# A change to a kernel

A Trainium2 kernel in raw Bass. Each change is traced through the code before it is run; then its result is given, and at the end why.

## The inputs

From the reference program:

~~~python
kernel_name = 'mk_lm_tower_d1_tok_ids1024_r4_1207b3'
~~~

The reference program's inputs, by name, type and shape:

~~~text
x: int32 [2, 2048]
L0_tok_A: float32 [50257, 64]
L0_tok_B: float32 [64, 256]
L0_attn_Wq: float32 [256, 256]
L0_attn_bq: float32 [256]
L0_attn_Wk: float32 [256, 256]
L0_attn_bk: float32 [256]
L0_attn_Wv: float32 [256, 256]
L0_attn_bv: float32 [256]
L0_attn_Wo: float32 [256, 256]
L0_attn_bo: float32 [256]
L0_ffn_Wr: float32 [48, 256]
L0_ffn_W1: float32 [48, 4, 256, 256]
L0_ffn_b1: float32 [48, 4, 256]
L0_ffn_W2: float32 [48, 4, 256, 64]
L0_ffn_b2: float32 [48, 4, 64]
~~~

## The kernel

This version passes the check below. Parts that the changes do not touch are left out, as marked.

~~~python
from contextlib import ExitStack
import concourse.bass as bass
from concourse import mybir
P = 128
F32 = mybir.dt.float32
BF16 = mybir.dt.bfloat16
I32 = mybir.dt.int32
U32 = mybir.dt.uint32
ALU = mybir.AluOpType
ACT = mybir.ActivationFunctionType
AX = mybir.AxisListType
LN_EPS = 1e-5
LOWEST = -3.0e38
def wait_from_first(eng, sem, count):
    if isinstance(count, int) and count <= 0:
        return
    eng.wait_ge(sem, count)
def tower_kernel(nc, ids, A, B, WqT, WkT, WvT, WoT, bqkv, bo, WrT, W1, b1T, W2, b2, out):
    RANK, E = B.shape
    NX, _, EW = W1.shape
    T = ids.shape[0] * ids.shape[1]
    NB, S = 2, T // 2
    NT = T // P
    H, D = 16, E // 16
    NH2 = E // P
    CH = 512
    TC = CH // P
    NC = T // CH
    QT = S // P
    SUB = 4
    MID = EW // (NH2 * SUB)
    MH = MID // P
    KO = E // SUB
    CAP = int(1.5 * T / NX)
    SCALE = 1.0 / float(D) ** 0.5
    G = CH // 8
    assert CAP == P and NB * NX <= P and NC % 2 == 0 and G == 64 and 8 * D == P and H == D
    h_dram = nc.dram_tensor("h_dram", [T, E], F32).ap()
    qkv_dram = nc.dram_tensor("qkv_dram", [NC, 3, E, CH], F32).ap()
    xn_dram = nc.dram_tensor("xn_dram", [T, E], F32).ap()
    ctx = ExitStack()
    with ctx:
        def sb(name, shape, dt=F32):
            return ctx.enter_context(nc.sbuf_tensor(name, shape, dt))
        def sem(name):
            return ctx.enter_context(nc.semaphore(name))
        big = sb("big", [P, 4 * P * G])
        q_bd = [big[:, n * P * G:(n + 1) * P * G].rearrange("p (m g) -> p m g", g=G) for n in (0, 1)]
        v_bd = [big[:, n * P * G:(n + 1) * P * G].rearrange("p (m g) -> p m g", g=G) for n in (2, 3)]
# ... lines 50 to 53 left out
        k_op = sb("k_op", [P, 2, H, G])
        y_t = sb("y_t", [P, NH2, NB, H, P])
        work = sb("work", [P, 5760])
        ident = sb("ident", [P, P])
# ... lines 58 to 69 stand in the diff
        rstd = sb("rstd", [P, 2])
        rows_sb = sb("rows_sb", [P, 2 * TC, RANK])
        def carve(base, at, n):
            return base[:, at:at + n], at + n
        at = 0
        wqkv_sb, at = carve(work, at, 3 * NH2 * E)
        wqkv_sb = wqkv_sb.rearrange("p (w h e) -> p w h e", w=3, h=NH2)
        xnT, at = carve(work, at, 2 * NH2 * CH)
        xnT = xnT.rearrange("p (k h t) -> p k h t", k=2, h=NH2)
        rowsT, at = carve(work, at, P)
        h_sb, at = carve(work, at, 2 * E)
        h_sb = h_sb.rearrange("p (k e) -> p k e", k=2)
        xn, at = carve(work, at, 2 * E)
        xn = xn.rearrange("p (k e) -> p k e", k=2)
        prob = sb("prob", [P, G, H])
        prob_t = sb("prob_t", [P, G * H])
        row_max = sb("row_max", [P, G])
        row_sum = sb("row_sum", [P, G])
        qkv_sb, at = carve(work, at, 2 * CH)
# ... lines 89 to 104 stand in the diff
        y_flat = y_t[:, :, :, :, :].rearrange("p w b h r -> p (w b h r)")
        at = 0
        top, at = carve(y_flat, at, CAP)
        top_at, at = carve(y_flat, at, CAP)
        top_atf, at = carve(y_flat, at, CAP)
        topT, at = carve(y_flat, at, P)
# ... lines 111 to 116 stand in the diff
        sel_mask, at = carve(y_flat, at, NX)
        sel_v, at = carve(y_flat, at, NX)
        sel_max, at = carve(y_flat, at, NX)
        sel_w, at = carve(y_flat, at, NX)
        sel_if, at = carve(y_flat, at, NX)
        sel_rden, at = carve(y_flat, at, NX)
        rev_if, at = carve(y_flat, at, NX)
        tok_idx, at = carve(y_flat, at, NX)
        tok_idx = tok_idx.bitcast(I32)
        at = 0
        xg, at = carve(work, at, 4 * E)
        xg = xg.rearrange("p (k e) -> p k e", k=4)
        xgT, at = carve(work, at, 2 * E)
        xgT = xgT.rearrange("p (k e) -> p k e", k=2)
        act, at = carve(work, at, 2 * SUB * MH * P)
        act = act.rearrange("p (k s t) -> p k s t", k=2, t=P)
        y_sb, at = carve(work, at, 4 * E)
        y_sb = y_sb.rearrange("p (k e) -> p k e", k=4)
        assert at <= 5760
        bank = [ctx.enter_context(nc.psum_tensor(f"bank{i}", [P, CH], F32)) for i in range(4)]
        sc_ps = ctx.enter_context(nc.psum_tensor("sc_ps", [P, 2, CH], F32))
        pt_ps = ctx.enter_context(nc.psum_tensor("pt_ps", [P, 2, CH], F32))
# ... lines 139 to 144 stand in the diff
        s_rowsT = sem("s_rowsT")
# ... lines 146 to 152 stand in the diff
        s_rstd = sem("s_rstd")
        s_xn = sem("s_xn")
        s_xT = sem("s_xT")
        s_xT_sb = sem("s_xT_sb")
# ... lines 157 to 163 stand in the diff
        s_exp = sem("s_exp")
        s_sum = sem("s_sum")
# ... lines 166 to 168 left out
        s_pt_sb = sem("s_pt_sb")
        s_pv = sem("s_pv")
# ... lines 171 to 178 stand in the diff
        t_mv = sem("t_mv")
        t_std = sem("t_std")
        t_rstd = sem("t_rstd")
        t_xn = sem("t_xn")
        t_xn_st = [sem(f"t_xn_st{k}") for k in range(2)]
        t_xT = sem("t_xT")
# ... lines 185 to 190 stand in the diff
        c_T_sb = sem("c_T_sb")
        c_rev = sem("c_rev")
# ... lines 193 to 203 left out
        e_y = sem("e_y")
        e_yb = sem("e_yb")
# ... lines 206 to 213 stand in the diff
            eng.dma_start(w_slot[s][:, EW:WN], W2[bass.ds(e, 1), :, :].rearrange("a p n -> (a p) n")).then_inc(e_w[s], 16)
        def embed_chunks(eng, step):
            for c in range(4):
                step(c, c % 2, True, c >= 1, c >= 2)
            with eng.Fori(2, NC // 2) as i:
                for u in range(2):
                    step(2 * i + u, u, True, True, True)
            step(NC, 0, False, True, True)
            step(NC + 1, 1, False, False, True)
# ... lines 223 to 299 stand in the diff
                new = sp.snap(e + WS)
                sp.wait_ge(e_y, e + 1)
# ... lines 302 to 314 left out
        def _(pool):
            pool.memset(ident[:, :], 0.0).then_inc(s_id, 1)
            pool.memset(eps[:, :], LN_EPS).then_inc(s_const, 1)
# ... lines 318 to 320 left out
            for n in range(2):
                pool.memset(v_bd[n][:, :, :], 0.0).then_inc(s_zero, 1)
            pool.wait_ge(s_ids, 16)
            for t in range(NT):
                k = t % (2 * TC)
                if t >= 2 * TC:
                    pool.wait_ge(s_rowsT, (t - 2 * TC) // 2 + 1)
                pool.indirect_dma_start(out=rows_sb[:, k, :], out_offset=None, in_=A,
# ... lines 329 to 346 stand in the diff
            pool.wait_ge(s_id, 3)
            pool.affine_select(out=flip[:, :], in_=flip[:, :], compare_op=ALU.not_equal, fill=1.0,
                               base=1 - P, pattern=[[1, P]], channel_multiplier=1).then_inc(s_const, 1)
            pool.affine_select(out=first_row[:, :], in_=first_row[:, :], compare_op=ALU.not_equal, fill=1.0,
# ... lines 351 to 358 stand in the diff
                pool.indirect_dma_start(out=xg[:, e % 4, :], out_offset=None, in_=xn_dram,
                                        in_offset=bass.IndirectOffsetOnAxis(ap=tok_idx[:, e:e + 1], axis=0)
                                        ).then_inc(e_xg[e % 4], 16)
            def add_out(e):
# ... lines 363 to 365 left out
                pool.indirect_dma_start(out=out, out_offset=bass.IndirectOffsetOnAxis(ap=tok_idx[:, e:e + 1], axis=0),
                                        in_=y_sb[:, e % 4, :], in_offset=None, compute_op=ALU.add).then_inc(e_out, 16)
# ... lines 368 to 370 left out
                if e >= 2:
                    add_out(e - 2)
# ... lines 373 to 400 stand in the diff
                    last = pe.matmul(bank[2 + n % 2][:, :], wqkv_sb[:, n // 2, h, f:f + P], xnT[:, cp, h, :],
# ... lines 402 to 486 stand in the diff
            pe.wait_ge(s_const, 5)
            pe.wait_ge(c_T_sb, 2)
            pe.matmul(bank[2][:, 0:NX], flip[:, :], topT[:, 64:64 + NX], start=True, stop=True)
            pe.matmul(bank[2][:, 64:64 + NX], flip[:, :], topiT[:, 64:64 + NX], start=True, stop=True)
            pe.matmul(bank[2][:, 128:128 + NX], first_row[:, :], topT[:, 0:NX], start=True, stop=True)
# ... lines 492 to 494 left out
            pe.matmul(bank[3][:, 0:NX], ones[:, :], sel_w[:, :], start=True, stop=True).then_inc(c_sum, 1)
# ... lines 496 to 515 left out
            def down(e, k, s):
# ... lines 517 to 523 left out
                last.then_inc(e_y, 1)
# ... lines 525 to 531 left out
            with pe.Fori(1, NX // WS) as i:
                for s in range(WS):
                    expert(WS * i + s, s, i + 1)
            down(NX - 1, 1, WS - 1)
# ... lines 536 to 554 stand in the diff
                sc.wait_ge(s_qkv, 6 * c + n + 1)
                if not (isinstance(c, int) and c == 0 and n < 2):
                    sc.wait_ge(s_qkv_st[k], 16 * (3 * c + n // 2))
                src, dst = bank[2 + k][:, :], qkv_sb[:, k, :]
                if n // 2 == 2:
                    src = src.rearrange("p (g u) -> p g u", u=8)
                    dst = dst.rearrange("p (u g) -> p g u", u=8)
                sc.activation(dst, src, ACT.Identity, bias=bqkv_sb[:, n:n + 1]).then_inc(s_qkv_sb, 1)
            def exponentials(c):
                sc.wait_ge(s_sub, c + 1)
                sc.activation(prob[:, :, :], prob[:, :, :], ACT.Exp, scale=SCALE).then_inc(s_exp, 1)
            def prob_t_copy(c):
                sc.wait_ge(s_pt, c + 1)
                wait_from_first(sc, s_pv, c)
# ... lines 569 to 628 stand in the diff
                    if half == 0:
                        wait_from_first(sc, e_y, e - 1)
                    for q in range(4):
                        n = 4 * half + q
                        last = sc.activation(act[:, k, n, :], h_bank[2 * k + half][:, q * P:(q + 1) * P], ACT.Gelu,
                                             bias=b1_sb[:, bass.ds(e * SUB * MH + n, 1)])
                    last.then_inc(e_act, 1)
            for e in range(2):
                gelus(e, e)
            with sc.Fori(1, NX // 2) as i:
                for k in range(2):
# ... lines 640 to 667 stand in the diff
                dve.tensor_reduce(row_max[:, :], scores_v, axis=AX.X, op=ALU.max).then_inc(s_max, 1)
                dve.wait_ge(s_max, c + 1)
                wait_from_first(dve, s_pt, c)
                dve.tensor_tensor(prob[:, :, :], scores_v, row_max[:, :].unsqueeze(2).to_broadcast([P, G, H]),
                                  ALU.subtract).then_inc(s_sub, 1)
            def probabilities(c):
                dve.wait_ge(s_exp, c + 1)
                dve.tensor_reduce(row_sum[:, :], prob[:, :, :], axis=AX.X, op=ALU.add).then_inc(s_sum, 1)
                dve.wait_ge(s_sum, c + 1)
                dve.reciprocal(row_sum[:, :], row_sum[:, :]).then_inc(s_rsum, 1)
                dve.wait_ge(s_rsum, c + 1)
# ... lines 679 to 716 stand in the diff
            def link(ins):
# ... lines 718 to 722 left out
            for n in range(steps):
                eight = top[0:LP, 8 * n:8 * n + 8]
                dve.max(eight, logits[0:LP, :]).then_inc(c_max, 1)
                dve.wait_ge(c_max, n + 1)
                dve.max_index(top_u[0:LP, 8 * n:8 * n + 8], eight, logits[0:LP, :]).then_inc(c_rep, 1)
                dve.match_replace(logits[0:LP, :], eight, logits[0:LP, :], LOWEST).then_inc(c_rep, 1)
# ... lines 729 to 773 left out
def kernel(x, L0_tok_A, L0_tok_B, L0_attn_Wq, L0_attn_bq, L0_attn_Wk, L0_attn_bk, L0_attn_Wv, L0_attn_bv,
# ... lines 775 to 780 left out
    x, A, B = np.asarray(x), np.asarray(L0_tok_A), np.asarray(L0_tok_B)
    E = B.shape[1]
    W1, W2 = np.asarray(L0_ffn_W1), np.asarray(L0_ffn_W2)
    NX, SUB, _, MID = W1.shape
# ... lines 785 to 804 left out
~~~

## The check

Each version is built for the chip and then run in the instruction-level simulator with its race detector on. The run must end, and the outputs must be finite and agree with the reference within bounds. A version can fail by a data race, a semaphore race, a deadlock, NaN or inf, wrong values, a read of memory that it has not written, or a refusal by the build. The simulator fills memory that was never written with NaN and refuses most reads of bytes that still belong to an earlier tile. The race detector takes semaphore waits and drains, with what follows from them, as order. Queue order serves between TensorE's matmuls and transposes, except in the row-tile case below; on another engine it does not order a compute instruction's write after an earlier compute instruction's read, whatever the distance. It also counts as data races, when nothing orders them, two engines on one PSUM bank and 32-partition quadrant, reads included; two matmuls from different row tiles of one tiling mode into one bank and quadrant; and two Pool instructions in which different Q7 cores both read or both write the same 16 partitions, the cores being counted from each operand's start partition. A wait on an engine's compute instruction covers its earlier compute instructions. Most reads of SBUF or PSUM bytes last written under another tensor's name are refused, padding included.

## Change 1, to the kernel above

~~~diff
--- before.py
+++ after.py
@@ -58,12 +58,11 @@
         eps = sb("eps", [P, 1])
         pad = sb("pad", [P, 2])
         ids_sb = sb("ids_sb", [P, NT], I32)
-        b_sb = sb("b_sb", [2 * RANK, E])
+        b_sb = sb("b_sb", [P, 2 * E])
         bqkv_sb = sb("bqkv_sb", [P, 3 * NH2])
         bo_sb = sb("bo_sb", [P, E])
         wo_sb = sb("wo_sb", [P, NH2, E])
         wr_sb = sb("wr_sb", [P, NH2, NX])
-        b1_sb = sb("b1_sb", [P, NX * SUB * MH])
         bn6 = sb("bn6", [P, 2, 6])
         mean_var = sb("mean_var", [P, 2, 2])
         std = sb("std", [P, 2])
@@ -89,16 +88,13 @@
         qkv_sb = qkv_sb.rearrange("p (k t) -> p k t", k=2)
         assert at <= 5760
         at = 0
-        res_sb, at = carve(work, at, 2 * E)
-        res_sb = res_sb.rearrange("p (k e) -> p k e", k=2)
-        h2_sb, at = carve(work, at, 2 * E)
-        h2_sb = h2_sb.rearrange("p (k e) -> p k e", k=2)
-        xn2, at = carve(work, at, 2 * E)
-        xn2 = xn2.rearrange("p (k e) -> p k e", k=2)
-        att_sb, at = carve(work, at, 2 * E)
-        att_sb = att_sb.rearrange("p (k h r) -> p k h r", k=2, h=NH2)
+        res_sb, at = carve(work, at, 4 * E)
+        h2_sb, at = carve(work, at, 4 * E)
+        xn2, at = carve(work, at, 4 * E)
+        res_sb, h2_sb, xn2 = (v.rearrange("p (k n e) -> p k n e", k=2, n=2) for v in (res_sb, h2_sb, xn2))
         xn2T, at = carve(work, at, 2 * E)
-        xn2T = xn2T.rearrange("p (k e) -> p k e", k=2)
+        xn2T = xn2T.rearrange("p (h t) -> p h t", h=NH2)
+        att_sb = prob[:, :, :].rearrange("p g h -> p (g h)").rearrange("p (k h n r) -> p k h n r", k=2, h=NH2, n=2)
         logits, at = carve(work, at, S)
         LP = 64 + NX
         assert at <= 5760
@@ -111,6 +107,7 @@
         topiT, at = carve(y_flat, at, P)
         b2_sb, at = carve(y_flat, at, WB * E)
         b2_sb = b2_sb.rearrange("p (k e) -> p k e", k=WB)
+        b1_sb, at = carve(y_flat, at, NX * SUB * MH)
         flip, at = carve(y_flat, at, P)
         first_row, at = carve(y_flat, at, P)
         ones, at = carve(y_flat, at, P)
@@ -139,6 +136,7 @@
         s_const = sem("s_const")
         s_id = sem("s_id")
         s_zero = sem("s_zero")
+        s_bzero = sem("s_bzero")
         s_ids = sem("s_ids")
         s_w = sem("s_w")
         s_rows = [sem(f"s_rows{k}") for k in range(8)]
@@ -146,7 +144,7 @@
         s_rowsT_sb = sem("s_rowsT_sb")
         s_h = sem("s_h")
         s_h_sb = sem("s_h_sb")
-        s_h_st = [sem(f"s_h_st{k}") for k in range(2)]
+        s_h_st = sem("s_h_st")
         s_bn = sem("s_bn")
         s_mv = sem("s_mv")
         s_std = sem("s_std")
@@ -157,7 +155,8 @@
         s_qkv = sem("s_qkv")
         s_qkv_sb = sem("s_qkv_sb")
         s_qkv_st = [sem(f"s_qkv_st{k}") for k in range(2)]
-        s_ops = [sem(f"s_ops{k}") for k in range(2)]
+        s_qk = [sem(f"s_qk{k}") for k in range(2)]
+        s_v = [sem(f"s_v{k}") for k in range(2)]
         s_sc = sem("s_sc")
         s_max = sem("s_max")
         s_sub = sem("s_sub")
@@ -171,8 +170,8 @@
         s_y = sem("s_y")
         t_att = sem("t_att")
         t_res = [sem(f"t_res{k}") for k in range(2)]
+        t_res_b = sem("t_res_b")
         t_o = sem("t_o")
-        t_add = sem("t_add")
         t_h2 = sem("t_h2")
         t_h2_st = [sem(f"t_h2_st{k}") for k in range(2)]
         t_bn = sem("t_bn")
@@ -185,6 +184,7 @@
         t_xT_sb = sem("t_xT_sb")
         t_lg = sem("t_lg")
         t_lg_sb = sem("t_lg_sb")
+        s_b1 = sem("s_b1")
         c_fill = sem("c_fill")
         c_top = sem("c_top")
         c_T = sem("c_T")
@@ -206,8 +206,6 @@
         e_y_sb = sem("e_y_sb")
         e_out = sem("e_out")
         block = ctx.enter_context(nc.Block())
-        PROJ = ((0,), (1, 2), (3, 4), (5,))
-        OPS = 16 * 24
         prob_f = prob[:, :, :].rearrange("p g h -> p (g h)")
         def load_weights(eng, e, s):
             eng.dma_start(w_slot[s][:, 0:EW], W1[bass.ds(e, 1), :, :].rearrange("a p n -> (a p) n")).then_inc(e_w[s], 16)
@@ -223,77 +221,92 @@
         @block.sync
         def _(sp):
             sp.dma_start(ids_sb[:, :], ids).then_inc(s_ids, 16)
-            for k in range(2):
-                sp.dma_start(b_sb[k * RANK:(k + 1) * RANK, :], B).then_inc(s_w, 16)
+            sp.wait_ge(s_bzero, 1)
+            for k in range(2):
+                sp.dma_start(b_sb[k * RANK:(k + 1) * RANK, k * E:(k + 1) * E], B).then_inc(s_w, 16)
             for n, w in enumerate((WqT, WkT, WvT)):
                 sp.dma_start(wqkv_sb[:, n, :, :], w.rearrange("(h p) e -> p h e", p=P)).then_inc(s_w, 16)
             sp.dma_start(bqkv_sb[:, :], bqkv).then_inc(s_w, 16)
             sp.dma_start(wo_sb[:, :, :], WoT.rearrange("(h p) e -> p h e", p=P)).then_inc(s_w, 16)
             sp.dma_start(wr_sb[:, :, :], WrT.rearrange("(h p) e -> p h e", p=P)).then_inc(s_w, 16)
             sp.dma_start(bo_sb[:, :], bo.to_broadcast([P, E])).then_inc(s_w, 16)
-            sp.dma_start(b1_sb[:, :], b1T).then_inc(s_w, 16)
             h_rows = h_dram.rearrange("(c b t u) e -> c t b u e", b=8, t=8, u=8)
             def store_h(c, j):
-                k = j % 2
-                sp.wait_ge(s_h_sb, c * TC + j + 1)
-                for tt in range(2):
-                    if j == TC - 1 and tt == 1:
+                sp.wait_ge(s_h_sb, 2 * c + j + 1)
+                for n in range(4):
+                    k, tt = n // 2, n % 2
+                    if j == 0 and n == 3:
                         wait_from_first(sp, s_pv, c - 2)
-                    sp.dma_start(h_rows[bass.ds(c, 1), 2 * j + tt, :, :, :].rearrange("c b u e -> (c b) u e"),
-                                 h_sb[G * tt:G * tt + G, k, :]).then_inc(s_h_st[k], 16)
+                    sp.dma_start(h_rows[bass.ds(c, 1), 4 * j + n, :, :, :].rearrange("c b u e -> (c b) u e"),
+                                 h_sb[G * tt:G * tt + G, k, :]).then_inc(s_h_st, 16)
             def store_qkv(c, n):
                 sp.wait_ge(s_qkv_sb, 6 * c + n + 1)
                 sp.dma_start(qkv_dram[bass.ds(c, 1), n // 2, (n % 2) * P:(n % 2) * P + P, :]
                              .rearrange("c f t -> (c f) t"), qkv_sb[:, n % 2, :]).then_inc(s_qkv_st[n % 2], 16)
-            def load_operands(c, cp):
+            def operand_source(c, w, t):
+                return qkv_dram[bass.ds(c, 1), w, :, G * t:G * t + G]
+            def load_qk(c, cp):
+                sp.wait_ge(s_qkv_st[0], 48 * c + 32)
+                sp.wait_ge(s_qkv_st[1], 48 * c + 32)
+                for t in range(8):
+                    r = slice(D * t, D * t + D)
+                    sp.dma_start(q_bd[cp][r, H * t:H * t + H, :],
+                                 operand_source(c, 0, t).rearrange("c (h d) g -> (c d) h g", d=D)).then_inc(s_qk[cp], 16)
+                    sp.dma_start(k_op[r, cp, :, :],
+                                 operand_source(c, 1, t).rearrange("c (h d) g -> (c d) h g", d=D)).then_inc(s_qk[cp], 16)
+            def load_v(c, cp):
                 sp.wait_ge(s_qkv_st[0], 48 * (c + 1))
                 sp.wait_ge(s_qkv_st[1], 48 * (c + 1))
                 for t in range(8):
-                    r = slice(D * t, D * t + D)
-                    src = [qkv_dram[bass.ds(c, 1), w, :, G * t:G * t + G] for w in range(3)]
-                    sp.dma_start(q_bd[cp][r, H * t:H * t + H, :], src[0].rearrange("c (h d) g -> (c d) h g", d=D)
-                                 ).then_inc(s_ops[cp], 16)
-                    sp.dma_start(k_op[r, cp, :, :], src[1].rearrange("c (h d) g -> (c d) h g", d=D)
-                                 ).then_inc(s_ops[cp], 16)
-                    sp.dma_start(v_bd[cp][r, D * t:D * t + D, :], src[2].rearrange("c (h d) g -> (c h) d g", d=D)
-                                 ).then_inc(s_ops[cp], 16)
+                    sp.dma_start(v_bd[cp][D * t:D * t + D, D * t:D * t + D, :],
+                                 operand_source(c, 2, t).rearrange("c (h d) g -> (c h) d g", d=D)).then_inc(s_v[cp], 16)
             def sp_step(c, cp, front, project, attend):
-                for j in range(TC):
-                    if front:
-                        store_h(c, j)
-                    if project:
-                        for n in PROJ[j]:
-                            store_qkv(c - 1, n)
+                if isinstance(c, int) and c == 1:
+                    sp.wait_ge(s_zero, 4)
+                if front:
+                    store_h(c, 0)
                 if project:
-                    if isinstance(c, int) and c == 1:
-                        sp.wait_ge(s_zero, 4)
+                    for n in range(4):
+                        store_qkv(c - 1, n)
                     if not front:
                         sp.wait_ge(s_pv, c - 2)
-                    load_operands(c - 1, 1 - cp)
+                    load_qk(c - 1, 1 - cp)
+                if front:
+                    store_h(c, 1)
+                if project:
+                    for n in range(4, 6):
+                        store_qkv(c - 1, n)
+                    load_v(c - 1, 1 - cp)
             embed_chunks(sp, sp_step)
             sp.wait_ge(s_pv, NC)
             for s in range(WS):
                 sp.dma_start(w_slot[s][:, 0:EW], W1[s, :, :]).then_inc(e_w[s], 16)
                 sp.dma_start(w_slot[s][:, EW:WN], W2[s, :, :]).then_inc(e_w[s], 16)
-            for k in range(2):
-                sp.wait_ge(s_h_st[k], 2 * 16 * NT // 2)
-            def load_res(t, k):
-                wait_from_first(sp, t_add, t - 1)
-                sp.dma_start(res_sb[:, k, :], h_dram[bass.ds(t * P, P), :]).then_inc(t_res[k], 16)
-            def store_tile(t, k):
-                sp.wait_ge(t_h2, t + 1)
-                sp.dma_start(out[bass.ds(t * P, P), :], h2_sb[:, k, :]).then_inc(t_h2_st[k], 16)
-                sp.wait_ge(t_xn, t + 1)
-                sp.dma_start(xn_dram[bass.ds(t * P, P), :], xn2[:, k, :]).then_inc(t_xn_st[k], 16)
+            sp.wait_ge(s_h_st, 64 * NT // 2)
+            def load_res(p, k):
+                wait_from_first(sp, t_h2, p - 1)
+                sp.dma_start(res_sb[:, k, :, :], h_dram[bass.ds(p * 2 * P, 2 * P), :].rearrange("(n p) e -> p n e", p=P)
+                             ).then_inc(t_res[k], 16)
+            def store_pair(p, k):
+                sp.wait_ge(t_h2, p + 1)
+                sp.dma_start(out[bass.ds(p * 2 * P, 2 * P), :].rearrange("(n p) e -> p n e", p=P), h2_sb[:, k, :, :]
+                             ).then_inc(t_h2_st[k], 16)
+                sp.wait_ge(t_xn, p + 1)
+                sp.dma_start(xn_dram[bass.ds(p * 2 * P, 2 * P), :].rearrange("(n p) e -> p n e", p=P), xn2[:, k, :, :]
+                             ).then_inc(t_xn_st[k], 16)
             load_res(0, 0)
             load_res(1, 1)
-            with sp.Fori(0, NT // 2 - 1) as i:
-                for k in range(2):
-                    store_tile(2 * i + k, k)
+            for k in range(2):
+                store_pair(k, k)
+                load_res(k + 2, k)
+            with sp.Fori(1, NT // 4 - 1) as i:
+                for k in range(2):
+                    store_pair(2 * i + k, k)
                     load_res(2 * i + k + 2, k)
             for k in range(2):
-                store_tile(NT - 2 + k, k)
-            sp.wait_ge(t_att, NT)
+                store_pair(NT // 2 - 2 + k, k)
+            sp.wait_ge(t_att, NT // 2)
+            sp.dma_start(b1_sb[:, :], b1T).then_inc(s_b1, 16)
             for e in range(WB):
                 sp.dma_start(b2_sb[:, e, :], b2[e:e + 1, :].to_broadcast([P, E])).then_inc(e_b2[e], 16)
             def refill(e, s):
@@ -329,18 +342,24 @@
                                         in_offset=bass.IndirectOffsetOnAxis(ap=ids_sb[:, t:t + 1], axis=0)
                                         ).then_inc(s_rows[k], 16)
             pool.wait_ge(s_y, 2 * NC)
-            def lay_tile(t, b, tt, k):
-                wait_from_first(pool, t_o, t - 1)
-                pool.tensor_copy(att_sb[:, k, :, :],
-                                 y_t[:, :, bass.ds(b, 1), bass.ds(tt, 1), :].rearrange("p h b t r -> p h (b t r)")
+            def lay_pair(p, b, pp, k):
+                wait_from_first(pool, t_o, p - 1)
+                pool.tensor_copy(att_sb[:, k, :, :, :].rearrange("p h n r -> p h (n r)"),
+                                 y_t[:, :, bass.ds(b, 1), bass.ds(2 * pp, 2), :].rearrange("p h b n r -> p h (b n r)")
                                  ).then_inc(t_att, 1)
-            lay_tile(0, 0, 0, 0)
-            lay_tile(1, 0, 1, 1)
-            with pool.Fori(1, NT // 2) as i:
-                for k in range(2):
-                    t = 2 * i + k
-                    lay_tile(t, t // QT, t % QT, k)
-            pool.wait_ge(t_att, NT)
+            def bias_pair(p, k):
+                pool.wait_ge(t_res[k], 16 * ((p - k) // 2 + 1))
+                pool.tensor_tensor(res_sb[:, k, :, :], res_sb[:, k, :, :], bo_sb[:, :].unsqueeze(1).to_broadcast([P, 2, E]),
+                                   ALU.add).then_inc(t_res_b, 1)
+            for k in range(2):
+                lay_pair(k, 0, k, k)
+                bias_pair(k, k)
+            with pool.Fori(1, NT // 4) as i:
+                for k in range(2):
+                    p = 2 * i + k
+                    lay_pair(p, p // (QT // 2), p % (QT // 2), k)
+                    bias_pair(p, k)
+            pool.wait_ge(t_att, NT // 2)
             pool.memset(flip[:, :], 0.0).then_inc(s_id, 1)
             pool.memset(first_row[:, :], 0.0).then_inc(s_id, 1)
             pool.memset(ones[:, :], 1.0).then_inc(s_const, 1)
@@ -351,8 +370,8 @@
                                base=0, pattern=[[0, P]], channel_multiplier=1).then_inc(s_const, 1)
             pool.wait_ge(c_done, 2)
             for k in range(2):
-                pool.wait_ge(t_xn_st[k], 16 * NT // 2)
-                pool.wait_ge(t_h2_st[k], 16 * NT // 2)
+                pool.wait_ge(t_xn_st[k], 16 * NT // 4)
+                pool.wait_ge(t_h2_st[k], 16 * NT // 4)
             def fetch(e):
                 if e >= 4:
                     pool.wait_ge(e_xgT, e - 3)
@@ -373,28 +392,28 @@
         @block.tensor
         def _(pe):
             pe.wait_ge(s_const, 2)
-            pe.wait_ge(s_w, 16 * 10)
-            def embed(t, j, slot, use):
-                k = j % 2
-                if k == 0:
-                    pe.wait_ge(s_rows[slot], 16 * use)
-                    pe.wait_ge(s_rows[slot + 1], 16 * use)
-                    wait_from_first(pe, s_xT_sb, t - 1)
-                    pe.transpose(bank[0][:, 0:P], rows_sb[:, slot:slot + 2, :].rearrange("p k r -> p (k r)"),
-                                 ident[:, :]).then_inc(s_rowsT, 1)
-                    pe.wait_ge(s_rowsT_sb, t // 2 + 1)
-                else:
-                    wait_from_first(pe, s_xT_sb, t - 1)
-                r = slice(RANK * k, RANK * k + RANK)
-                pe.matmul(bank[k][:, 0:E], rowsT[r, :], b_sb[r, :], start=True, stop=True).then_inc(s_h, 1)
-            def xn_transpose(t, k):
-                pe.wait_ge(s_xn, t + 1)
+            pe.wait_ge(s_w, 16 * 9)
+            def rows_transpose(c, cp, j):
+                slot = cp * TC + 2 * j
+                pe.wait_ge(s_rows[slot], 16 * ((c - cp) // 2 + 1))
+                pe.wait_ge(s_rows[slot + 1], 16 * ((c - cp) // 2 + 1))
+                wait_from_first(pe, s_h_sb, 2 * c + j)
+                pe.transpose(bank[0][:, 0:P], rows_sb[:, slot:slot + 2, :].rearrange("p k r -> p (k r)"),
+                             ident[:, :]).then_inc(s_rowsT, 1)
+            def embed(c, j):
+                pe.wait_ge(s_rowsT_sb, 2 * c + j + 1)
+                pe.matmul(bank[0][:, :], rowsT[:, :], b_sb[:, :], start=True, stop=True).then_inc(s_h, 1)
+            def xn_transpose(c, j):
+                pe.wait_ge(s_xn, 2 * c + j + 1)
+                wait_from_first(pe, s_xT_sb, 2 * c + j)
                 for h in range(NH2):
-                    last = pe.transpose(bank[k][:, h * P:(h + 1) * P], xn[:, k, h * P:(h + 1) * P], ident[:, :])
+                    for k in range(2):
+                        last = pe.transpose(bank[1][:, (2 * h + k) * P:(2 * h + k + 1) * P],
+                                            xn[:, k, h * P:(h + 1) * P], ident[:, :])
                 last.then_inc(s_xT, 1)
             def project(c, cp, n):
                 if n == 0:
-                    pe.wait_ge(s_xT_sb, (c + 1) * TC)
+                    pe.wait_ge(s_xT_sb, 2 * c + 2)
                 wait_from_first(pe, s_qkv_sb, 6 * c + n - 1)
                 f = (n % 2) * P
                 for h in range(NH2):
@@ -402,85 +421,100 @@
                                      start=(h == 0), stop=(h == NH2 - 1))
                 last.then_inc(s_qkv, 1)
             def scores(c, cp):
-                pe.wait_ge(s_ops[cp], OPS * ((c - cp) // 2 + 1))
-                wait_from_first(pe, s_y, 2 * c)
+                pe.wait_ge(s_qk[cp], 16 * 16 * ((c - cp) // 2 + 1))
+                wait_from_first(pe, s_sub, c)
                 for g in range(G):
                     last = pe.matmul(sc_ps[:, g // 32, (g % 32) * H:(g % 32 + 1) * H], q_bd[cp][:, :, g],
                                      k_op[:, cp, :, g], start=True, stop=True)
                 last.then_inc(s_sc, 1)
             def prob_transpose(c):
                 pe.wait_ge(s_prob, c + 1)
-                wait_from_first(pe, s_pt_sb, c)
+                wait_from_first(pe, s_y, 2 * c)
                 for b in range(8):
                     last = pe.transpose(pt_ps[:, b // 4, (b % 4) * P:(b % 4 + 1) * P], prob_f[:, b * P:(b + 1) * P],
                                         ident[:, :])
                 last.then_inc(s_pt, 1)
             def value_product(c, cp):
+                pe.wait_ge(s_v[cp], 16 * 8 * ((c - cp) // 2 + 1))
                 pe.wait_ge(s_pt_sb, c + 1)
                 for t in range(8):
                     for b in range(8):
                         g = 8 * t + b
-                        last = pe.matmul(sc_ps[:, g // 32, (g % 32) * H:(g % 32 + 1) * H], v_bd[cp][:, :, g],
+                        last = pe.matmul(pt_ps[:, g // 32, (g % 32) * H:(g % 32 + 1) * H], v_bd[cp][:, :, g],
                                          prob_t[:, b * P + t * H:b * P + (t + 1) * H], start=True, stop=True)
                 last.then_inc(s_pv, 1)
             def pe_step(c, cp, front, proj, attend):
+                if front:
+                    rows_transpose(c, cp, 0)
+                if proj:
+                    xn_transpose(c - 1, 1)
+                if front:
+                    embed(c, 0)
+                if proj:
+                    project(c - 1, 1 - cp, 0)
+                    project(c - 1, 1 - cp, 1)
                 if attend:
                     scores(c - 2, cp)
-                for j in range(TC):
-                    t = c * TC + j
-                    if front:
-                        embed(t, j, cp * TC + j, (c - cp) // 2 + 1)
-                    if j > 0 and front:
-                        xn_transpose(t - 1, (j - 1) % 2)
-                    if j == 0 and proj:
-                        xn_transpose(t - 1, 1)
-                    if proj:
-                        for n in PROJ[j]:
-                            project(c - 1, 1 - cp, n)
+                if front:
+                    rows_transpose(c, cp, 1)
+                    xn_transpose(c, 0)
+                    embed(c, 1)
+                if proj:
+                    for n in (2, 3, 4):
+                        project(c - 1, 1 - cp, n)
                 if attend:
                     prob_transpose(c - 2)
+                if proj:
+                    project(c - 1, 1 - cp, 5)
+                if attend:
                     value_product(c - 2, cp)
             embed_chunks(pe, pe_step)
             pe.wait_ge(s_y, 2 * NC)
             pe.wait_ge(s_qkv_sb, 6 * NC)
-            def wo_product(t, k):
-                pe.wait_ge(t_att, t + 1)
-                wait_from_first(pe, t_add, t - 1)
+            def wo_product(p, k):
+                pe.wait_ge(t_att, p + 1)
+                wait_from_first(pe, t_h2, p - 1)
+                for n in range(2):
+                    for h in range(NH2):
+                        last = pe.matmul(bank[2 + k][:, n * E:(n + 1) * E], att_sb[:, k, h, n, :], wo_sb[:, h, :],
+                                         start=(h == 0), stop=(h == NH2 - 1))
+                last.then_inc(t_o, 1)
+            def xn2_transpose(p, k):
+                pe.wait_ge(t_xn, p + 1)
+                wait_from_first(pe, t_xT_sb, p - 1)
                 for h in range(NH2):
-                    last = pe.matmul(bank[2 + k][:, 0:E], att_sb[:, k, h, :], wo_sb[:, h, :],
-                                     start=(h == 0), stop=(h == NH2 - 1))
-                last.then_inc(t_o, 1)
-            def xn2_transpose(t, k):
-                pe.wait_ge(t_xn, t + 1)
-                wait_from_first(pe, t_xT_sb, t - 1)
+                    for n in range(2):
+                        last = pe.transpose(bank[k][:, (2 * h + n) * P:(2 * h + n + 1) * P],
+                                            xn2[:, k, n, h * P:(h + 1) * P], ident[:, :])
+                last.then_inc(t_xT, 1)
+            def router(p, k, b):
+                pe.wait_ge(t_xT_sb, p + 1)
+                wait_from_first(pe, t_lg_sb, p - 1)
                 for h in range(NH2):
-                    last = pe.transpose(bank[k][:, h * P:(h + 1) * P], xn2[:, k, h * P:(h + 1) * P], ident[:, :])
-                last.then_inc(t_xT, 1)
-            def router(t, k, b):
-                pe.wait_ge(t_xT_sb, t + 1)
-                wait_from_first(pe, t_lg_sb, t - 1)
-                ps = sc_ps[64 * b:64 * b + NX, k, 0:P]
-                for h in range(NH2):
-                    last = pe.matmul(ps, wr_sb[:, h, :], xn2T[:, k, h * P:(h + 1) * P],
+                    last = pe.matmul(sc_ps[64 * b:64 * b + NX, k, 0:2 * P], wr_sb[:, h, :], xn2T[:, h, :],
                                      start=(h == 0), stop=(h == NH2 - 1))
                 last.then_inc(t_lg, 1)
+            HP = QT // 2
             wo_product(0, 0)
-            for b in range(NB):
-                for t, k in ((b * QT + 1, 1),):
-                    wo_product(t, k)
-                    xn2_transpose(t - 1, 1 - k)
-                    router(t - 1, 1 - k, b)
-                with pe.Fori(1, QT // 2) as i:
-                    for k in range(2):
-                        t = b * QT + 2 * i + k
-                        wo_product(t, k)
-                        xn2_transpose(t - 1, 1 - k)
-                        router(t - 1, 1 - k, b)
-                if b == 0:
-                    wo_product(QT, 0)
-                xn2_transpose((b + 1) * QT - 1, 1)
-                router((b + 1) * QT - 1, 1, b)
-            pe.wait_ge(t_lg_sb, NT)
+            wo_product(1, 1)
+            for k in range(2):
+                xn2_transpose(k, k)
+                wo_product(k + 2, k)
+                router(k, k, 0)
+            with pe.Fori(1, HP // 2) as i:
+                for k in range(2):
+                    xn2_transpose(2 * i + k, k)
+                    wo_product(2 * i + k + 2, k)
+                    router(2 * i + k, k, 0)
+            with pe.Fori(HP // 2, HP - 1) as i:
+                for k in range(2):
+                    xn2_transpose(2 * i + k, k)
+                    wo_product(2 * i + k + 2, k)
+                    router(2 * i + k, k, 1)
+            for k in range(2):
+                xn2_transpose(NT // 2 - 2 + k, k)
+                router(NT // 2 - 2 + k, k, 1)
+            pe.wait_ge(t_lg_sb, NT // 2)
             pe.wait_ge(c_top, 2)
             pe.transpose(bank[0][:, 0:LP], top[0:LP, :], ident[0:LP, 0:LP]).then_inc(c_T, 1)
             pe.transpose(bank[1][:, 0:LP], top_atf[0:LP, :], ident[0:LP, 0:LP]).then_inc(c_T, 1)
@@ -536,19 +570,17 @@
         @block.scalar
         def _(sc):
             def h_copy(c, j):
-                t, k = c * TC + j, j % 2
-                sc.wait_ge(s_h, t + 1)
-                wait_from_first(sc, s_xn, t - 1)
-                if not (isinstance(c, int) and c == 0 and j < 2):
-                    sc.wait_ge(s_h_st[k], 32 * (c * (TC // 2) + j // 2))
-                sc.activation(h_sb[:, k, :], bank[k][:, 0:E], ACT.Identity).then_inc(s_h_sb, 1)
-            def root(t, k):
-                sc.wait_ge(s_mv, t + 1)
-                sc.activation(std[:, k:k + 1], mean_var[:, k, 1:2], ACT.Sqrt, bias=eps[:, :]).then_inc(s_std, 1)
+                sc.wait_ge(s_h, 2 * c + j + 1)
+                wait_from_first(sc, s_xn, 2 * c + j)
+                wait_from_first(sc, s_h_st, 64 * (2 * c + j))
+                sc.activation(h_sb[:, :, :].rearrange("p k e -> p (k e)"), bank[0][:, :], ACT.Identity).then_inc(s_h_sb, 1)
+            def root(c, j):
+                sc.wait_ge(s_mv, 4 * c + 2 * j + 2)
+                sc.activation(std[:, :], mean_var[:, :, 1], ACT.Sqrt, bias=eps[:, :]).then_inc(s_std, 1)
             def xT_copy(c, cp, j):
-                sc.wait_ge(s_xT, c * TC + j + 1)
+                sc.wait_ge(s_xT, 2 * c + j + 1)
                 wait_from_first(sc, s_qkv, 6 * (c - 1))
-                sc.activation(xnT[:, cp, :, j * P:(j + 1) * P], bank[j % 2][:, 0:E].rearrange("p (h t) -> p h t", h=NH2),
+                sc.activation(xnT[:, cp, :, j * 2 * P:(j + 1) * 2 * P], bank[1][:, :].rearrange("p (h t) -> p h t", h=NH2),
                               ACT.Identity).then_inc(s_xT_sb, 1)
             def bias_add(c, n):
                 k = n % 2
@@ -569,60 +601,81 @@
                 sc.activation(prob_t[:, :], pt_ps[:, :, :].rearrange("p a x -> p (a x)"), ACT.Identity).then_inc(s_pt_sb, 1)
             def y_out(c, batch, part):
                 sc.wait_ge(s_pv, c + 1)
-                pv = sc_ps[:, :, :].rearrange("p a x -> p (a x)").rearrange("p (t w b h) -> p w b t h", w=2, b=8, h=H)
+                pv = pt_ps[:, :, :].rearrange("p a x -> p (a x)").rearrange("p (t w b h) -> p w b t h", w=2, b=8, h=H)
                 yv = y_t[:, :, :, :, :].rearrange("p w b h (c q r) -> p w b c q r h", q=8, r=4)
                 for w in range(2):
                     dst = yv[:, w, bass.ds(batch, 1), bass.ds(part, 1), :, :, :].rearrange("p b c q r h -> p (b c q) r h")
                     sc.activation(dst, pv[:, w, :, :, :], ACT.Identity).then_inc(s_y, 1)
             def act_step(c, cp, front, proj, attend):
-                for j in range(TC):
-                    if front:
-                        h_copy(c, j)
-                        root(c * TC + j, j % 2)
-                    if j > 0 and front:
-                        xT_copy(c, cp, j - 1)
-                    if j == 0 and proj:
-                        xT_copy(c - 1, 1 - cp, TC - 1)
-                    if proj:
-                        for n in PROJ[j]:
-                            bias_add(c - 1, n)
-                    if attend and j == 1:
-                        exponentials(c - 2)
+                if proj:
+                    xT_copy(c - 1, 1 - cp, 1)
+                if front:
+                    h_copy(c, 0)
+                if proj:
+                    bias_add(c - 1, 0)
+                if front:
+                    root(c, 0)
+                if proj:
+                    bias_add(c - 1, 1)
+                if front:
+                    xT_copy(c, cp, 0)
+                    h_copy(c, 1)
+                if attend:
+                    exponentials(c - 2)
+                if proj:
+                    bias_add(c - 1, 2)
+                if front:
+                    root(c, 1)
+                if proj:
+                    bias_add(c - 1, 3)
+                    bias_add(c - 1, 4)
                 if attend:
                     prob_t_copy(c - 2)
+                if proj:
+                    bias_add(c - 1, 5)
+                if attend:
                     y_out(c - 2, (c - 2) // (NC // NB), (c - 2) % (NC // NB))
             embed_chunks(sc, act_step)
-            def root2(t, k):
-                sc.wait_ge(t_mv, t + 1)
-                sc.activation(std[:, k:k + 1], mean_var[:, k, 1:2], ACT.Sqrt, bias=eps[:, :]).then_inc(t_std, 1)
-            def xn2T_copy(t, k):
-                sc.wait_ge(t_xT, t + 1)
-                wait_from_first(sc, t_lg, t - 1)
-                sc.activation(xn2T[:, k, :], bank[k][:, 0:E], ACT.Identity).then_inc(t_xT_sb, 1)
-            def logits_out(t, k, b, tt):
-                sc.wait_ge(t_lg, t + 1)
-                sc.activation(logits[64 * b:64 * b + NX, bass.ds(tt * P, P)], sc_ps[64 * b:64 * b + NX, k, 0:P],
+            def root2(p):
+                sc.wait_ge(t_mv, 2 * p + 2)
+                sc.activation(std[:, :], mean_var[:, :, 1], ACT.Sqrt, bias=eps[:, :]).then_inc(t_std, 1)
+            def xn2T_copy(p, k):
+                sc.wait_ge(t_xT, p + 1)
+                wait_from_first(sc, t_lg, p)
+                sc.activation(xn2T[:, :, :], bank[k][:, :].rearrange("p (h t) -> p h t", h=NH2), ACT.Identity
+                              ).then_inc(t_xT_sb, 1)
+            def logits_out(p, k, b, pp):
+                sc.wait_ge(t_lg, p + 1)
+                sc.activation(logits[64 * b:64 * b + NX, bass.ds(pp * 2 * P, 2 * P)], sc_ps[64 * b:64 * b + NX, k, 0:2 * P],
                               ACT.Identity).then_inc(t_lg_sb, 1)
+            HP = QT // 2
             sc.wait_ge(c_fill, 1)
-            root2(0, 0)
-            for b in range(NB):
-                root2(b * QT + 1, 1)
-                xn2T_copy(b * QT, 0)
-                logits_out(b * QT, 0, b, 0)
-                with sc.Fori(1, QT // 2) as i:
-                    for k in range(2):
-                        t = b * QT + 2 * i + k
-                        root2(t, k)
-                        xn2T_copy(t - 1, 1 - k)
-                        logits_out(t - 1, 1 - k, b, 2 * i + k - 1)
-                if b == 0:
-                    root2(QT, 0)
-                xn2T_copy((b + 1) * QT - 1, 1)
-                logits_out((b + 1) * QT - 1, 1, b, QT - 1)
+            root2(0)
+            for k in range(2):
+                root2(k + 1)
+                xn2T_copy(k, k)
+                logits_out(k, k, 0, k)
+            with sc.Fori(1, HP // 2) as i:
+                for k in range(2):
+                    root2(2 * i + k + 1)
+                    xn2T_copy(2 * i + k, k)
+                    logits_out(2 * i + k, k, 0, 2 * i + k)
+            with sc.Fori(HP // 2, HP - 1) as i:
+                for k in range(2):
+                    root2(2 * i + k + 1)
+                    xn2T_copy(2 * i + k, k)
+                    logits_out(2 * i + k, k, 1, 2 * i + k - HP)
+            for k in range(2):
+                p = NT // 2 - 2 + k
+                if k == 0:
+                    root2(p + 1)
+                xn2T_copy(p, k)
+                logits_out(p, k, 1, p - HP)
             sc.wait_ge(c_dve, 8)
             sc.activation(sel_w[:, :], sel_v[:, :], ACT.Exp).then_inc(c_exp, 1)
             sc.wait_ge(c_done, 2)
             h_bank = [sc_ps[:, 0, :], sc_ps[:, 1, :], pt_ps[:, 0, :], pt_ps[:, 1, :]]
+            sc.wait_ge(s_b1, 16)
             def gelus(e, k):
                 for half in range(2):
                     sc.wait_ge(e_h, 2 * e + half + 1)
@@ -640,28 +693,31 @@
                     gelus(2 * i + k, k)
         @block.vector
         def _(dve):
+            dve.memset(b_sb[:, :], 0.0).then_inc(s_bzero, 1)
             for n in range(2):
                 dve.memset(q_bd[n][:, :, :], 0.0).then_inc(s_zero, 1)
-            def rowsT_copy(t):
-                dve.wait_ge(s_rowsT, t // 2 + 1)
-                wait_from_first(dve, s_h, t)
+            def rowsT_copy(c, j):
+                dve.wait_ge(s_rowsT, 2 * c + j + 1)
+                wait_from_first(dve, s_h, 2 * c + j)
                 dve.tensor_copy(rowsT[:, :], bank[0][:, 0:P]).then_inc(s_rowsT_sb, 1)
-            def norm(src, dst, k, t, m_bn, m_mv, m_std, m_rstd, m_out):
-                dve.bn_stats(bn6[:, k, :], src).then_inc(m_bn, 1)
-                dve.wait_ge(m_bn, t + 1)
+            def norm(src, dst, p, m_bn, m_mv, m_std, m_rstd, m_out):
+                for k in range(2):
+                    dve.bn_stats(bn6[:, k, :], src[:, k, :]).then_inc(m_bn, 1)
+                dve.wait_ge(m_bn, 2 * p + 2)
                 dve.memset(pad[:, 0:1], 0.0)
-                dve.bn_aggr(mean_var[:, k, :], bn6[:, k, :]).then_inc(m_mv, 1)
-                dve.wait_ge(m_std, t + 1)
-                dve.reciprocal(rstd[:, k:k + 1], std[:, k:k + 1]).then_inc(m_rstd, 1)
-                dve.wait_ge(m_rstd, t + 1)
-                dve.tensor_scalar(dst, src, mean_var[:, k, 0:1], rstd[:, k:k + 1], ALU.subtract,
-                                  ALU.mult).then_inc(m_out, 1)
-            def tile_norm(t, k):
-                if k == 0:
-                    rowsT_copy(t)
-                dve.wait_ge(s_h_sb, t + 1)
-                wait_from_first(dve, s_xT, t - 1)
-                norm(h_sb[:, k, :], xn[:, k, :], k, t, s_bn, s_mv, s_std, s_rstd, s_xn)
+                for k in range(2):
+                    dve.bn_aggr(mean_var[:, k, :], bn6[:, k, :]).then_inc(m_mv, 1)
+                dve.wait_ge(m_std, p + 1)
+                dve.reciprocal(rstd[:, :], std[:, :]).then_inc(m_rstd, 1)
+                dve.wait_ge(m_rstd, p + 1)
+                for k in range(2):
+                    last = dve.tensor_scalar(dst[:, k, :], src[:, k, :], mean_var[:, k, 0:1], rstd[:, k:k + 1],
+                                             ALU.subtract, ALU.mult)
+                last.then_inc(m_out, 1)
+            def pair_norm(c, j):
+                dve.wait_ge(s_h_sb, 2 * c + j + 1)
+                wait_from_first(dve, s_xT, 2 * c + j)
+                norm(h_sb, xn, 2 * c + j, s_bn, s_mv, s_std, s_rstd, s_xn)
             scores_v = sc_ps[:, :, :].rearrange("p a (g h) -> p (a g) h", h=H)
             def less_max(c):
                 dve.wait_ge(s_sc, c + 1)
@@ -679,38 +735,40 @@
                 dve.tensor_tensor(prob[:, :, :], prob[:, :, :], row_sum[:, :].unsqueeze(2).to_broadcast([P, G, H]),
                                   ALU.mult).then_inc(s_prob, 1)
             def dve_step(c, cp, front, proj, attend):
-                for j in range(TC):
-                    if front:
-                        tile_norm(c * TC + j, j % 2)
-                    if attend and j == 0:
-                        less_max(c - 2)
-                    if attend and j == 2:
-                        probabilities(c - 2)
+                if front:
+                    rowsT_copy(c, 0)
+                    pair_norm(c, 0)
+                if attend:
+                    less_max(c - 2)
+                if front:
+                    rowsT_copy(c, 1)
+                if attend:
+                    probabilities(c - 2)
+                if front:
+                    pair_norm(c, 1)
             embed_chunks(dve, dve_step)
             dve.wait_ge(s_pv, NC)
-            for k in range(2):
-                dve.wait_ge(s_h_st[k], 32 * NT // 2)
+            dve.wait_ge(s_h_st, 64 * NT // 2)
             dve.memset(logits[0:64, :], LOWEST).then_inc(c_fill, 1)
-            def out_tile(t, k):
-                dve.wait_ge(t_o, t + 1)
-                dve.wait_ge(t_res[k], 16 * ((t - k) // 2 + 1))
-                if not (isinstance(t, int) and t < 2):
-                    dve.wait_ge(t_h2_st[k], 16 * ((t - k) // 2))
-                dve.tensor_tensor(h2_sb[:, k, :], bank[2 + k][:, 0:E], res_sb[:, k, :], ALU.add).then_inc(t_add, 1)
-                dve.wait_ge(t_add, t + 1)
-                dve.tensor_tensor(h2_sb[:, k, :], h2_sb[:, k, :], bo_sb[:, :], ALU.add).then_inc(t_h2, 1)
-                dve.wait_ge(t_h2, t + 1)
-                if not (isinstance(t, int) and t < 2):
-                    dve.wait_ge(t_xn_st[k], 16 * ((t - k) // 2))
-                wait_from_first(dve, t_xT, t - 1)
-                norm(h2_sb[:, k, :], xn2[:, k, :], k, t, t_bn, t_mv, t_std, t_rstd, t_xn)
-            for k in range(2):
-                out_tile(k, k)
-            with dve.Fori(1, NT // 2) as i:
-                for k in range(2):
-                    out_tile(2 * i + k, k)
-            dve.wait_ge(t_lg_sb, NT)
-            dve.wait_ge(t_att, NT)
+            def out_pair(p, k):
+                dve.wait_ge(t_o, p + 1)
+                dve.wait_ge(t_res_b, p + 1)
+                if not (isinstance(p, int) and p < 2):
+                    dve.wait_ge(t_h2_st[k], 16 * ((p - k) // 2))
+                dve.tensor_tensor(h2_sb[:, k, :, :], bank[2 + k][:, :].rearrange("p (n e) -> p n e", n=2),
+                                  res_sb[:, k, :, :], ALU.add).then_inc(t_h2, 1)
+                dve.wait_ge(t_h2, p + 1)
+                if not (isinstance(p, int) and p < 2):
+                    dve.wait_ge(t_xn_st[k], 16 * ((p - k) // 2))
+                wait_from_first(dve, t_xT, p - 1)
+                norm(h2_sb[:, k, :, :], xn2[:, k, :, :], p, t_bn, t_mv, t_std, t_rstd, t_xn)
+            for k in range(2):
+                out_pair(k, k)
+            with dve.Fori(1, NT // 4) as i:
+                for k in range(2):
+                    out_pair(2 * i + k, k)
+            dve.wait_ge(t_lg_sb, NT // 2)
+            dve.wait_ge(t_att, NT // 2)
             steps = CAP // 8
             top_u = top_at[:, :].bitcast(U32)
             chain = [0]
~~~

### Trace

1. The diff, hunk by hunk.
- `b_sb` becomes `[P, 2 * E]`; `b1_sb` leaves its own tensor for a carve of `y_flat`.
- `res_sb`, `h2_sb`, `xn2` double in `work`; `xn2T` becomes one buffer; `att_sb` becomes a view of `prob`; `logits` moves.
- Semaphores: `s_bzero`, `s_qk`, `s_v`, `t_res_b`, `s_b1` are new; `s_h_st` becomes single; `s_ops`, `t_add` go.
- SP: h stores by pairs of tiles, q/k loads split from v, tail by pairs.
- Pool: `lay_pair`, `bias_pair` (`bo` added there).
- PE: block-diagonal embed in `bank[0]`, transposes in `bank[1]`, value product in `pt_ps`, new order, pair tail.
- ACT: pair copies, new order. DVE: pair norm, `b_sb` memset, `out_pair`.

2. Sizes. `G == 64` and `8 * D == P` give E = 256 and NH2 = 2. The rows transpose fills 128 columns, so RANK = 64. The `y_out` view (c, 8, 4) of 128 gives four chunks per batch: NC = 8, T = 4096, NT = 32, QT = 16, NX = 48. Tail carve: 3·1024 + 512 + 2048 = 5632 ≤ 5760. Named SBUF changes by +1024 B (`b_sb`) and −1536 B (`b1_sb`), since `gelus` uses 8 columns per expert. It shrinks. `y_flat` holds 8192 words; WB is left out, but each `e_b2[e]` is a semaphore and small WB leaves ample room.

3. Is `b_sb` fully written before the matmul? DVE memsets it and increments `s_bzero`; SP waits, then loads two diagonal blocks. The `s_w` loads count 2+3+1+1+1+1 = 9, matching `16 * 9`. `rowsT[:, :]` times `b_sb` gives tile k in columns 256k, exactly one 2 KiB bank. Closed.

4. `bank[0]` and `rowsT`. Pair index p = 2c+j. The transpose waits `s_h_sb` ≥ p, so ACT has read the previous pair; the embed waits `s_rowsT_sb` ≥ p+1, so DVE has read the transpose; `rowsT_copy` waits `s_h` ≥ p. Pool's refill of slot 0 at t = 8 waits `s_rowsT` ≥ 1, which is still one transpose per two slots. Closed.

5. `bank[1]`, `xn`, `xnT`. Transposes go to column (2h+k)·128; the copy reads "(h t)" with t = 256 into tokens 256j, so tile 2j+k is placed right. Rewriting the bank waits `s_xT_sb` ≥ p, rewriting `xn` waits `s_xT` ≥ p, and rewriting `xnT[cp]` waits `s_qkv` ≥ 6(c−1). All three old readers are covered.

6. `s_h_st` now carries four DMAs per pair. Can partial increments of later stores satisfy `64 * (2 * c + j)`? A later store waits for an `s_h_sb` increment from the very `h_copy` behind that wait, so only complete counts qualify. The row index 4j+n equals 2(2j+k)+tt. The end value is 64·16 = 1024. No semaphore race.

7. q/k loaded early. After stores n = 0..3 of a chunk each `s_qkv_st` is 48c+32, and SP issues n = 4 only later, so the count is exact and q and k are in DRAM. Reuse of the operand buffers: `wait_from_first(sp, s_pv, c - 2)` at n == 3 precedes `load_qk(c-1)`, covering chunk c−3. Trip c = 8 waits explicitly. Counts 16·16 and 16·8 match 16 and 8 DMAs. `s_zero` ≥ 4 precedes the first load. Closed.

8. PSUM for attention. Scores rewrite `sc_ps` after `s_sub` ≥ c, the last DVE read of it. `pt_ps`: transpose after `s_y` ≥ 2c, ACT copy, value product after `s_pt_sb`, then `y_out` reads. Each handover between engines has a wait. Closed.

9. Does the new order cycle? Middle step c: PE does transpose(c,0), xn(c−1,1), embed(c,0), project 0 and 1, scores. ACT copies h, adds bias 0, takes the root after DVE `pair_norm(c,0)`, then bias 1. DVE `less_max` needs scores, already issued; then `rowsT_copy(c,1)` lets embed(c,1) run; ACT does `h_copy(c,1)` and the exponential; DVE does probabilities and `pair_norm(c,1)`. Projects 2, 3, 4 need biases 0, 1, 2. ACT reaches bias 3 and 4 after root(c,1), before `prob_t_copy`; project 5 needs bias 3. `h_copy(c,1)` needs only `store_h(c,0)`; bias 4 needs store 2, which SP issues before `load_qk`. Steps 0, 1, 8 and 9 drop pieces without removing an awaited one. No cycle.

10. DVE write-after-read in `norm`. `mean_var` and `rstd` are rewritten for p after the previous `tensor_scalar` read them; the wait on `m_bn` ≥ 2p+2 is for later DVE instructions, and a wait covers earlier ones. `bn6` is covered by `m_std` ≥ p. ACT rewrites `std` after `m_mv` ≥ 2p+2, behind the previous reciprocal. The Trainium skill's VectorE page says the drain does not make same-engine read-after-write safe; the waits on `m_bn`, `m_std`, `m_rstd` stand there. In `less_max`, `row_max` is covered through `s_sc`, whose scores waited `s_sub`.

11. The larger overlap: `logits` at 3584..5632 now covers `qkv_sb` from 4736. Are those store DMAs finished at the fill? `load_v(7)` waits both `s_qkv_st` at 384, `value_product(7)` waits `s_v`, and DVE waits `s_pv` ≥ 8. `h_sb` is covered by `s_h_st` ≥ 1024. `res_sb`, `h2_sb`, `xn2` lie over weights and `xnT`, last read by PE before `s_pv` reaches 8. Closed. Everything stays named `work`.

12. `att_sb` over `prob`: 2·2·2·128 = 1024 words; Pool waits `s_y` ≥ 16, after the last transpose. `b1_sb` over `y_t`: SP waits `t_att` ≥ 16, all Pool reads done, and ACT waits `s_b1` before `gelus`.

13. Tail counts. Sixteen pairs: SP stores 0,1, then 2..13, then 14,15; loads reach 15. PE products reach 15, routers 0..7 use b = 0 and 8..15 b = 1. Roots run 0, 1–2, 3–8, 9–14, 15. `t_xn_st[k]` and `t_h2_st[k]` end at 128 = 16·32/4.

14. Tail buffers. `load_res(p)` waits `t_h2` ≥ p−1, so DVE has read p−2; Pool adds `bo` after `t_res`, DVE waits `t_res_b`. `bo_sb` arrival reaches Pool through PE's `s_w` and `s_y`. `out_pair` has one PSUM input, as the PSUM page of the Trainium skill requires. `h2_sb` is rewritten after `t_h2_st`, and the previous pair's `t_bn` wait covers DVE's own old reads. The single `xn2T` is rewritten after `t_lg` ≥ p. The two accumulation groups in one `bank[2+k]` run one after the other, so the second `start` clears bits, not data.

15. Tail cycle? Pool `lay_pair(p+2)` stands behind `bias_pair(p+1)`, whose load follows `store_pair(p-1)`, needing only `t_xn` ≥ p. PE at product p+2 has already waited `t_xn` ≥ p+1. ACT's `root2(p+1)` needs product p+1, issued before `xn2_transpose(p)`. No cycle.

16. Weighing: no fault was met. The riskiest new access is the `logits` fill over `qkv_sb`, closed by `dve.wait_ge(s_pv, NC)` through `s_v`. Hidden expert lines keep a small doubt; the forecast is a pass.

Verdict before the run: it passes the check (chance of passing: 86 in 100).

### Result

The version passed the check.

## Why change 1 passed

A near version failed with a data race:

~~~text
PsumBankConflict: PSUM bank conflict (core 0): PE WRITE(bank0) and the earlier PE WRITE(bank0) both use PSUM bank 0, partitions 0-31, and nothing orders them: the earlier instruction is PE instruction #2 and engine PE is only synchronized with PE instructions through #1. PSUM collision: two Tensor Engine matmuls from different row tiles (stationary operands at SBUF partitions 0 and 64, tiling mode 64x128) write the same PSUM bank quadrant (partitions 0-127 and 0-127) without ordering. The PE array runs different row tiles of one tiling mode concurrently; on trn2 this is NRT error 1004 (PSUM_COLLISION) at 4 or more fp32 columns per matmul and silently wrong sums at 1-2 columns.
[cut]
~~~

From that version to this one (the hunks that bear on the fault; 8 others are left out):

~~~diff
--- before.py
+++ after.py
@@ -59,10 +59,9 @@
         pad = sb("pad", [P, 2])
         ids_sb = sb("ids_sb", [P, NT], I32)
-        b_sb = sb("b_sb", [2 * RANK, E])
+        b_sb = sb("b_sb", [P, 2 * E])
         bqkv_sb = sb("bqkv_sb", [P, 3 * NH2])
         bo_sb = sb("bo_sb", [P, E])
         wo_sb = sb("wo_sb", [P, NH2, E])
         wr_sb = sb("wr_sb", [P, NH2, NX])
-        b1_sb = sb("b1_sb", [P, NX * SUB * MH])
         bn6 = sb("bn6", [P, 2, 6])
         mean_var = sb("mean_var", [P, 2, 2])
@@ -137,4 +137,5 @@
         s_id = sem("s_id")
         s_zero = sem("s_zero")
+        s_bzero = sem("s_bzero")
         s_ids = sem("s_ids")
         s_w = sem("s_w")
@@ -220,6 +222,7 @@
         def _(sp):
             sp.dma_start(ids_sb[:, :], ids).then_inc(s_ids, 16)
-            for k in range(2):
-                sp.dma_start(b_sb[k * RANK:(k + 1) * RANK, :], B).then_inc(s_w, 16)
+            sp.wait_ge(s_bzero, 1)
+            for k in range(2):
+                sp.dma_start(b_sb[k * RANK:(k + 1) * RANK, k * E:(k + 1) * E], B).then_inc(s_w, 16)
             for n, w in enumerate((WqT, WkT, WvT)):
                 sp.dma_start(wqkv_sb[:, n, :, :], w.rearrange("(h p) e -> p h e", p=P)).then_inc(s_w, 16)
@@ -397,8 +403,5 @@
             def embed(c, j):
                 pe.wait_ge(s_rowsT_sb, 2 * c + j + 1)
-                for k in range(2):
-                    r = slice(RANK * k, RANK * k + RANK)
-                    last = pe.matmul(bank[0][:, k * E:(k + 1) * E], rowsT[r, :], b_sb[r, :], start=True, stop=True)
-                last.then_inc(s_h, 1)
+                pe.matmul(bank[0][:, :], rowsT[:, :], b_sb[:, :], start=True, stop=True).then_inc(s_h, 1)
             def xn_transpose(c, j):
                 pe.wait_ge(s_xn, 2 * c + j + 1)
@@ -690,4 +694,5 @@
         @block.vector
         def _(dve):
+            dve.memset(b_sb[:, :], 0.0).then_inc(s_bzero, 1)
             for n in range(2):
                 dve.memset(q_bd[n][:, :, :], 0.0).then_inc(s_zero, 1)
~~~

The easiest place to break is the merged embedding. Two 128-row tiles of `h` now share `bank[0]`: 2 × 256 fp32 columns fill one bank.

The near version wrote the halves with two matmuls, using `rowsT[r, :]` and `b_sb[r, :]` at partitions 0 and 64. Its message reports two such writes to bank 0 from "different row tiles", "tiling mode 64x128", with nothing ordering them. The pair is likely k = 0 and k = 1 of the first embed. Disjoint columns do not help. The rule comes from the message and the check; the PSUM page also says that different row tiles may not access one bank at the same time.

This version issues one matmul, `pe.matmul(bank[0][:, :], rowsT[:, :], b_sb[:, :], ...)`, over all 128 rows, so there is no second row tile. `b_sb` must then be block-diagonal: `dve.memset(b_sb[:, :], 0.0)` increments `s_bzero`, SP waits for it, the loads fill the two diagonal blocks, and `pe.wait_ge(s_w, 16 * 9)` covers all nine loads. The zero blocks cancel the other tile's rows.

The kernel before the change also used row slices, but it wrote `bank[k]`, a different bank for each half.

On a chip. No chip run of this version is shown, and a pass in the simulator leaves that open.

The trace in hindsight. The forecast was right. Step 3 decided the embed: zeroed blocks, ordered loads, nine counted DMAs, one full bank. It never named the row-tile rule that the single matmul avoids, so that risk was closed without being tested.

Step 9 is false in "`h_copy(c,1)` needs only `store_h(c,0)`": it also waits `s_h` ≥ 2c+2 and `s_xn` ≥ 2c+1. Both come from earlier work, so the absence of a cycle stands. The same step also places the root after `pair_norm(c,0)`: `root(c,0)` waits only for the two `bn_aggr` counts on `s_mv` inside it, and the rest of that norm waits for the root through `s_std`.

Step 2 rested on a guess about WB; the pass settles that the carve fits. The pass also settles, for the simulator, the doubt about the hidden expert lines and the overlap of `logits` with `qkv_sb`.

To carry over. When matmuls with K below 128 are merged into one PSUM bank, check the start partitions of their stationary operands: different row tiles of one tiling mode must not write one bank and quadrant with nothing ordering them; separate banks, a wait or an explicit drain between them, or one full-height matmul with a zero-filled block-diagonal operand avoids this. Then check that the zeros are written before the loads.
